# A change to a kernel

A Trainium2 kernel in raw Bass. Each change is traced through the code before it is run; then its result is given, and at the end why.

## The inputs

From the reference program:

~~~python
kernel_name = 'mk_flamingo_gated_d2_seqx_r8_715ac1'
~~~

The reference program's inputs, by name, type and shape:

~~~text
x: float32 [8, 128, 256]
ctx_2048: float32 [8, 128, 256]
g_xattn: float32 [2]
g_ffn: float32 [2]
L0_xattn_Wq: float32 [256, 256]
L0_xattn_bq: float32 [256]
L0_xattn_Wk: float32 [256, 256]
L0_xattn_bk: float32 [256]
L0_xattn_Wv: float32 [256, 256]
L0_xattn_bv: float32 [256]
L0_xattn_Wo: float32 [256, 256]
L0_xattn_bo: float32 [256]
L0_ffn_router_w: float32 [256, 8]
L0_ffn_gate_w: float32 [8, 256, 512]
L0_ffn_up_w: float32 [8, 256, 512]
L0_ffn_down_w: float32 [8, 512, 256]
L1_xattn_q_w: float32 [256, 256]
L1_xattn_q_b: float32 [256]
L1_xattn_k_w: float32 [256, 256]
L1_xattn_k_b: float32 [256]
L1_xattn_v_w: float32 [256, 256]
L1_xattn_v_b: float32 [256]
L1_xattn_k_img_w: float32 [256, 256]
L1_xattn_k_img_b: float32 [256]
L1_xattn_v_img_w: float32 [256, 256]
L1_xattn_v_img_b: float32 [256]
L1_xattn_o_w: float32 [256, 256]
L1_xattn_o_b: float32 [256]
L1_xattn_norm_q_w: float32 [256]
L1_xattn_norm_k_w: float32 [256]
L1_xattn_norm_k_img_w: float32 [256]
L1_ffn_ln1_w: float32 [256]
L1_ffn_ln2_w: float32 [256]
L1_ffn_wq: float32 [256, 2048]
L1_ffn_wk: float32 [256, 2048]
L1_ffn_wv: float32 [256, 2048]
L1_ffn_wo: float32 [2048, 256]
L1_ffn_gate_w: float32 [16, 256]
L1_ffn_eg_w: float32 [16, 176, 256]
L1_ffn_eu_w: float32 [16, 176, 256]
L1_ffn_ed_w: float32 [16, 256, 176]
L1_ffn_sg_w: float32 [352, 256]
L1_ffn_su_w: float32 [352, 256]
L1_ffn_sd_w: float32 [256, 352]
~~~

## The kernel

This version passes the check below. Parts that the changes do not touch are left out, as marked.

~~~python
from contextlib import ExitStack
import concourse.bass as bass
from concourse import mybir
F32 = mybir.dt.float32
F32R = mybir.dt.float32r
BF16 = mybir.dt.bfloat16
ALU = mybir.AluOpType
ACT = mybir.ActivationFunctionType
AX = mybir.AxisListType
B, S, D = 8, 128, 256
P = 128
T = B * S
C = D // P
XH, XD = 16, 16
# ... lines 15 to 24 left out
class Chain:
    def __init__(self, eng, sem):
        self.eng, self.sem, self.base, self.n = eng, sem, 0, 0
    def link(self, ins):
        self.n += 1
        ins.then_inc(self.sem, 1)
        self.eng.wait_ge(self.sem, self.base + self.n)
    def leave(self, start, steps, count):
        assert self.n == steps, (self.n, steps)
        self.base, self.n = start + count * steps, 0
def after(eng, sem, n):
    if isinstance(n, int) and n <= 0:
        return
    eng.wait_ge(sem, n)
def build(nc, ctx_d, x_d, wx_d, vec_d, gate_d, rw0_d, rw1_d, moe0_d, moe1_d, attn_d, out_d):
    stack = ExitStack()
    with stack:
        def sb(name, shape, dt=F32, where=None):
            return (where or stack).enter_context(nc.sbuf_tensor(name, shape, dt))
        def sem(name):
# ... lines 45 to 54 stand in the diff
        ident = sb("ident", [P, P])
        identb = sb("identb", [P, P], BF16)
        zeros = sb("zeros", [P, 512], F32R)
# ... lines 58 to 63 left out
        Z = sb("Z", [P, B, D])
# ... lines 65 to 68 left out
        mhalf = sb("mhalf", [P, B])
        kms = sb("kms", [P, 4])
        def vec(name):
# ... lines 72 to 96 stand in the diff
        rows = 3 * 32
        sel = sb("sel", [rows, J0 * P], BF16, f)
# ... lines 99 to 136 left out
        sums = sb("sums", [P, B], where=g)
        rsum = sb("rsum", [P, B], where=g)
        causal = sb("causal", [P, S], where=g)
# ... lines 140 to 148 stand in the diff
        phase_end = sem("phase_end")
# ... lines 150 to 169 stand in the diff
                s.t_done = sem(f"f{n}_t_done")
                s.thi = sem(f"f{n}_thi")
# ... lines 172 to 195 left out
        xs = [Xs(0), Xs(1)]
# ... lines 197 to 203 left out
        def pool_wait(pool, sm_, n):
            after(pool, sm_, n)
            if not isinstance(n, int):
                pool.sem_inc(pool_turns, 1)
        def barrier(eng, k):
            eng.drain().then_inc(phase_end, 1)
            eng.wait_ge(phase_end, 5 * k)
        def three(pe, out, wh_, wl_, xh_, xl_, first, last, **kw):
# ... lines 212 to 376 stand in the diff
            for b in range(B):
                i = nc.vector.bn_stats(st[:, b, :], src[:, b, :])
            ch.link(i)
# ... lines 380 to 382 left out
            nc.vector.tensor_scalar(ms[:, :].unsqueeze(2), mv[:, :, 1:2], LN_EPS, None, ALU.add).then_inc(stats_done, 1)
# ... lines 384 to 386 left out
        def power(pool, use):
            pool.wait_ge(stats_done, use)
            nc.gpsimd.tensor_tensor(rstd[:, :], ms[:, :], mhalf[:, :], ALU.pow).then_inc(rstd_done, 1)
        def xattn_dve(dve, L, ch):
# ... lines 391 to 514 stand in the diff
                after(pe, lo_done, b - 1)
                for c in range(C):
                    m = nc.tensor.transpose(PS[:, b % 2, c * P:(c + 1) * P], src[b % 2][:, c * P:(c + 1) * P], ident[:, :])
                m.then_inc(done, 1)
        def columns_act(act, done, hi_done):
            for b in range(B):
                act.wait_ge(done, b + 1)
                nc.scalar.activation(tTh[:, :, b * S:(b + 1) * S], PS[:, b % 2, 0:D].rearrange("p (c s) -> p c s", c=C), ACT.Copy).then_inc(hi_done, 1)
        def columns_lo(dve, b, hi_done, lo_done):
            dve.wait_ge(hi_done, b + 1)
            split_lo(tTl[:, :, b * S:(b + 1) * S], PS[:, b % 2, 0:D].rearrange("p (c s) -> p c s", c=C), tTh[:, :, b * S:(b + 1) * S]).then_inc(lo_done, 1)
        def route_pe(pe, L):
            s = fs[L]
            lo_, hi_ = (0, E0) if L == 0 else (E0, E0 + E1)
            n = hi_ - lo_
            pe.wait_ge(rw_split, 2)
# ... lines 531 to 548 left out
        def route_dve(dve, L, ch):
# ... lines 550 to 556 left out
            scores = PS[:, 2, 0:B * E1].rearrange("p (b e) -> p b e", e=E1)[:, :, 0:n]
# ... lines 558 to 587 left out
            src = cw[:, :, 0:full]
            for part in range(3):
# ... lines 590 to 595 left out
                src = cr[:, :, 0:full]
# ... lines 597 to 611 left out
        def experts_pe(pe, L, J):
# ... lines 613 to 615 left out
            def down(u, half, par):
                pe.wait_ge(s.lo_done, u + 1)
                for c in range(C):
                    w0 = 2 * D + c * P
                    m = three(pe, acc(half, c), wh[par][:, w0:w0 + P], wl[par][:, w0:w0 + P], hhh[half][:, :], hhl[half][:, :], False, False, skip_group_check=True)
                m.then_inc(s.d_done, 1)
            def tile(j, par, cnt):
                pe.wait_ge(s.w_split, 3 * j + 3)
                for half in range(2):
                    u = 2 * j + half
                    t0 = half * HALF
                    for mat, bank, done, free in ((0, 0, s.g_done, s.silu_done), (1, 1, s.u_done, s.a_done)):
                        after(pe, free, u)
                        for c in range(C):
                            w0 = mat * D + c * P
# ... lines 631 to 668 left out
        def experts_pool(pool, L, J, start=0):
# ... lines 670 to 697 left out
        PRE_RING, PER_RING, PER_HI = 6, 12, 10
        def attn_pe(pe):
            def use(r):
                after(pe, ring_free, r - 3)
            def proj(h, par, which, half, r, si):
                use(r)
                pe.wait_ge(aw_split, 4 * h + 2)
                w, bank = which * D, PS[:, si % 4, :]
                if which < 2:
                    for c in range(C):
                        m = three(pe, bank, ah[par][:, w + c * P:w + (c + 1) * P], al[par][:, w + c * P:w + (c + 1) * P],
                                  tTh[:, c, half * HALF:(half + 1) * HALF], tTl[:, c, half * HALF:(half + 1) * HALF], c == 0, c == C - 1)
                else:
                    for t in range(4):
                        t0 = half * HALF + t * S
                        for c in range(C):
                            m = three(pe, bank[:, t * S:(t + 1) * S], tTh[:, c, t0:t0 + S], tTl[:, c, t0:t0 + S],
                                      ah[par][:, w + c * P:w + (c + 1) * P], al[par][:, w + c * P:w + (c + 1) * P], c == 0, c == C - 1)
                m.then_inc(ring_done, 1)
# ... lines 717 to 722 left out
            def wo(h, par):
                pe.wait_ge(aw_split, 4 * h + 4)
                for half in range(2):
                    for c in range(C):
                        w0 = 3 * D + c * P
# ... lines 728 to 773 left out
        def attn_act(act):
            def hi(dst, half, r, si):
                act.wait_ge(ring_done, r + 1)
                nc.scalar.activation(dst[:, half * HALF:(half + 1) * HALF], PS[:, si % 4, :], ACT.Copy).then_inc(ahi_done, 1)
            def exps(h, half):
                act.wait_ge(masked, 2 * h + half + 1)
                for t in range(4):
                    b = 4 * half + t
                    nc.scalar.activation(sm[:, b, :], sm[:, b, :], ACT.Exp, bias=nmx[:, b:b + 1], scale=AD ** -0.5,
                                         accum_out=sums[:, b:b + 1]).then_inc(aexp_done, 1)
# ... lines 784 to 812 left out
        def attn_dve(dve, ch):
            v = nc.vector
            def lo(h_, l_, half, hc, si):
                dve.wait_ge(ahi_done, hc)
                a0 = half * HALF
                split_lo(l_[:, a0:a0 + HALF], PS[:, si % 4, :], h_[:, a0:a0 + HALF]).then_inc(ring_free, 1)
            def mask(h, half, r, si):
                dve.wait_ge(ring_done, r + 1)
                part = sm[:, 4 * half:4 * half + 4, :]
# ... lines 822 to 827 left out
            def norm(h, half):
                dve.wait_ge(aexp_done, 8 * h + 4 * half + 4)
                part = sm[:, 4 * half:4 * half + 4, :]
                r4 = rsum[:, 4 * half:4 * half + 4]
                ch.link(v.reciprocal(r4, sums[:, 4 * half:4 * half + 4]))
                v.tensor_tensor(part, part, r4.unsqueeze(2).broadcast_to([P, 4, S]), ALU.mult).then_inc(norm_done, 1)
            def head(h, par, last):
                r, si, n = PRE_RING + h * PER_RING, PRE_RING, 1 - par
                hc = PRE_RING + h * PER_HI
                if last:
# ... lines 838 to 841 left out
                    at, vt, hc = 2, 4, hc - 4
# ... lines 843 to 888 left out
        def attn_sp(sp):
            def head(h, par, src):
                after(sp, aw_split, 4 * h - 4)
                sp.dma_start(araw[par][:, :], src).then_inc(aw_in[par], 16)
            head(0, 0, attn_d[0])
            head(1, 1, attn_d[1])
            with sp.Fori(1, AH // 2) as i:
                for par in range(2):
                    head(2 * i + par, par, attn_d[bass.ds(2 * i + par, 1), :, :].rearrange("a p n -> (a p) n"))
        Js = (J0, J1)
        Is = (I0, I1)
# ... lines 900 to 916 stand in the diff
            experts_sp(sp, 1, J1, moe1_d)
            for b in range(B):
                sp.wait_ge(fs[1].tile_out, b + 1)
                sp.dma_start(out_d[b], X[:, b, :]).then_inc(out_done, 16)
            sp.wait_ge(out_done, 16 * B)
        @block.gpsimd
        def _(pool):
# ... lines 924 to 942 stand in the diff
            gp.tensor_tensor(rwl[:, :, :], rw[:, :, :], rwh[:, :, :].bitcast(F32), ALU.subtract).then_inc(rw_split, 1)
            barrier(pool, 1)
            for L in range(2):
# ... lines 946 to 952 stand in the diff
                        v = sel[32 * part:32 * part + 32, 0:J * P]
                        i = gp.affine_select(out=v, in_=v, compare_op=ALU.is_ge, fill=0.0, base=base,
                                             pattern=[[sign, J * P]], channel_multiplier=-sign * I)
                    i.then_inc(pool_chain, 1)
                    pool.wait_ge(pool_chain, k + step + 1)
                experts_pool(pool, L, J)
                if L == 0:
                    barrier(pool, 2)
                    xattn_pool(pool, 1)
                    barrier(pool, 3)
# ... lines 963 to 969 stand in the diff
                    barrier(pool, 4)
        @block.scalar
# ... lines 972 to 977 stand in the diff
            route_act(act, 0)
            experts_act(act, 0, J0)
# ... lines 980 to 985 left out
            for half in range(2):
                for c in range(C):
                    act.wait_ge(wo_done, AH + 1)
                    nc.scalar.activation(ayT[:, c, half * HALF:(half + 1) * HALF], acc(half, c), ACT.Copy).then_inc(ay_out, 1)
# ... lines 990 to 995 left out
        def _(pe):
# ... lines 997 to 1018 left out
            rows_pe(pe, fs[1].y_out, fs[1].yt_done, fs[1].y_free)
        @block.vector
        def _(dve):
            v = nc.vector
            ch = Chain(dve, dve_chain)
            ch.link(v.memset(zeros[:, :].bitcast(F32), 0.0))
            ch.link(v.memset(mhalf[:, :], -0.5))
            for i in range(2):
                ch.link(v.memset(v17[i][:, :, :], 1.0))
            for e in range(E0):
                ch.link(v.memset(rank8[:, e:e + 1], float(E0 - e)))
            dve.wait_ge(x_in, 16)
            dve.wait_ge(vec_in, 64)
            dve.wait_ge(tg_done, 1)
            xattn_dve(dve, 0, ch)
            barrier(dve, 1)
            def normed(b, s_n, s_hi, s_lo, make):
# ... lines 1036 to 1059 left out
            def row_scales(use, tmp):
                for b in range(B):
                    scale = mean_square(Z[:, b, :], tmp[:, :], ms[:, b:b + 1])
                    if b < B - 1:
                        ch.link(scale)
                scale.then_inc(stats_done, 1)
                dve.wait_ge(rstd_done, use)
            def scaled(out, b, weight):
                return v.scalar_tensor_tensor(out=out[b % 2][:, :], in0=Z[:, b, :], scalar=rstd[:, b:b + 1], in1=vec(weight), op0=ALU.mult, op1=ALU.mult)
            row_scales(5, gjunk)
# ... lines 1070 to 1076 stand in the diff
                v.tensor_tensor(Z[:, b, :], PS[:, b % 2, 0:D], Z[:, b, :], ALU.add).then_inc(ay_free, 1)
            dve.wait_ge(ay_free, B)
# ... lines 1079 to 1081 left out
            for b in range(B):
                after(dve, s.t_done, b - 1)
                normed(b, s.n_done, s.thi, s.tlo, lambda b: scaled(fxn, b, "ln2").then_inc(s.n_done, 1))
            route_dve(dve, 1, ch)
            experts_dve(dve, 1, J1)
            for b in range(B):
                dve.wait_ge(s.yt_done, b + 1)
                v.tensor_tensor(Z[:, b, :], PS[:, b % 2, 0:D], Z[:, b, :], ALU.add).then_inc(s.y_free, 1)
                dve.wait_ge(s.y_free, b + 1)
                v.scalar_tensor_tensor(out=X[:, b, :], in0=Z[:, b, :], scalar=tg[:, 3:4], in1=X[:, b, :], op0=ALU.mult, op1=ALU.add).then_inc(s.tile_out, 1)
def kernel(**inputs):
# ... lines 1093 to 1100 left out
    def expert_tiles(gate, up, down, J):
        pad = ((0, J * P - gate.shape[0]), (0, 0))
        g, u, d = (np.pad(m, pad) for m in (gate, up, down))
        cols = [m.reshape(J, P, C, P).transpose(0, 3, 2, 1).reshape(J, P, D) for m in (g, u)]
        return np.concatenate(cols + [d.reshape(J, P, D)], axis=2)
    def rows_of(w):
# ... lines 1107 to 1113 stand in the diff
        "vec": np.concatenate([a[k] for k in (
            "L0_xattn_bk", "L0_xattn_bv", "L0_xattn_bq", "L0_xattn_bo", "L1_xattn_k_img_b", "L1_xattn_v_img_b",
# ... lines 1116 to 1131 left out
~~~

## The check

Each version is built for the chip and then run in the instruction-level simulator with its race detector on. The run must end, and the outputs must be finite and agree with the reference within bounds. A version can fail by a data race, a semaphore race, a deadlock, NaN or inf, wrong values, a read of memory that it has not written, or a refusal by the build. The simulator fills memory that was never written with NaN and refuses most reads of bytes that still belong to an earlier tile.

## Change 1, to the kernel above

~~~diff
--- before.py
+++ after.py
@@ -45,10 +45,8 @@
             return stack.enter_context(nc.semaphore(name))
         PS = stack.enter_context(nc.psum_tensor("PS", [P, 8, 512], F32))
         X = sb("X", [P, B, D])
-        ctxT = sb("ctxT", [P, B, C, S])
-        WXraw = sb("WXraw", [P, C, 4 * D])
-        WXh = [sb(f"WXh{i}", [P, C, 4 * D], F32R) for i in range(2)]
-        WXl = [sb(f"WXl{i}", [P, C, 4 * D], F32R) for i in range(2)]
+        WX = [sb(f"WX{i}", [P, C, 4 * D]) for i in range(2)]
+        halves = sb("halves", [P, 2])
         vecs = sb("vecs", [P, len(VEC), D])
         gates = sb("gates", [P, 4])
         tg = sb("tg", [P, 4])
@@ -72,25 +70,20 @@
             return vecs[:, VEC.index(name), :]
         a = ExitStack()
         xn = sb("xn", [P, D], where=a)
-        xTh = sb("xTh", [P, C, S], F32R, a)
-        xTl = sb("xTl", [P, C, S], F32R, a)
-        cTh = sb("cTh", [P, C, S], F32R, a)
-        cTl = sb("cTl", [P, C, S], F32R, a)
-        ks = sb("ks", [P, D], where=a)
+        xT = sb("xT", [P, C, S], where=a)
+        cT = [sb(f"cT{i}", [P, C, S], where=a) for i in range(2)]
+        kvs = sb("kvs", [P, 2 * D], where=a)
         qs = sb("qs", [P, D], where=a)
         junk = sb("junk", [P, D], where=a)
         v17 = [sb(f"v17_{i}", [P, XH, XD + 1], where=a) for i in range(2)]
-        k4 = sb("k4", [P, XH, 2, 2, XD], F32R, a)
-        q4 = sb("q4", [P, XH, 2, 2, XD], F32R, a)
-        kT4 = [sb(f"kT4_{i}", [P, XH // 2, S], F32R, a) for i in range(2)]
-        qT4 = [sb(f"qT4_{i}", [P, XH // 2, S], F32R, a) for i in range(2)]
-        prob = sb("prob", [P, XH, S], where=a)
+        k2T = [sb(f"k2T{i}", [P, C, 2, S], where=a) for i in range(2)]
+        qT = [sb(f"qT{i}", [P, C, S], where=a) for i in range(2)]
+        prob = [sb(f"prob{i}", [P, XH, S], where=a) for i in range(2)]
         probT = sb("probT", [P, XH, S], where=a)
         mx = sb("mx", [P, XH], where=a)
         rden = sb("rden", [P, XH], where=a)
         cx = sb("cx", [P, XH, XD], where=a)
-        cxTh = sb("cxTh", [P, C, S], F32R, a)
-        cxTl = sb("cxTl", [P, C, S], F32R, a)
+        cxT = sb("cxT", [P, C, S], where=a)
         otmp = sb("otmp", [P, D], where=a)
         a.close()
         f = ExitStack()
@@ -140,9 +133,8 @@
         gxn = [sb(f"gxn{i}", [P, D], where=g) for i in range(2)]
         gjunk = sb("gjunk", [P, D], where=g)
         g.close()
-        x_in, ctx_in, vec_in, out_done = sem("x_in"), sem("ctx_in"), sem("vec_in"), sem("out_done")
-        wx_in = [sem("wx_in0"), sem("wx_in1")]
-        wx_split = sem("wx_split")
+        x_in, vec_in, out_done = sem("x_in"), sem("vec_in"), sem("out_done")
+        wx_in = sem("wx_in")
         const_done, tg_done, rw_split = sem("const_done"), sem("tg_done"), sem("rw_split")
         pool_turns, stats_done, rstd_done = sem("pool_turns"), sem("stats_done"), sem("rstd_done")
         dve_chain, pool_chain = sem("dve_chain"), sem("pool_chain")
@@ -150,20 +142,20 @@
         class Xs:
             def __init__(s, n):
                 s.ln_done = sem(f"x{n}_ln_done")
-                s.ctx_split = sem(f"x{n}_ctx_split")
                 s.small_done = sem(f"x{n}_small_done")
-                s.small_free = sem(f"x{n}_small_free")
-                s.hi_done = sem(f"x{n}_hi_done")
+                s.act_free = sem(f"x{n}_act_free")
+                s.dve_free = sem(f"x{n}_dve_free")
                 s.tr_done = sem(f"x{n}_tr_done")
                 s.tr_free = sem(f"x{n}_tr_free")
                 s.k_ready = sem(f"x{n}_k_ready")
                 s.q_ready = sem(f"x{n}_q_ready")
-                s.heads_split = sem(f"x{n}_heads_split")
+                s.v_ready = sem(f"x{n}_v_ready")
+                s.normed = sem(f"x{n}_normed")
+                s.pool_steps = sem(f"x{n}_pool_steps")
                 s.scores_done = sem(f"x{n}_scores_done")
                 s.sub_done = sem(f"x{n}_sub_done")
                 s.exp_done = sem(f"x{n}_exp_done")
-                s.k_biased = sem(f"x{n}_k_biased")
-                s.pool_steps = sem(f"x{n}_pool_steps")
+                s.ctx_in = [sem(f"x{n}_ctx_in{i}") for i in range(2)]
         class Fs:
             def __init__(s, n):
                 s.n_done = sem(f"f{n}_n_done")
@@ -212,165 +204,162 @@
             nc.tensor.matmul(out, wh_, xh_, start=first, stop=False, **kw)
             nc.tensor.matmul(out, wh_, xl_, start=False, stop=False, **kw)
             return nc.tensor.matmul(out, wl_, xh_, start=False, stop=last, **kw)
-        PRE_SMALL, PER_SMALL, PRE_TR, PER_TR = 6, 6, 4, 8
+        PRE_SMALL, PER_SMALL, PRE_A, PER_A, PRE_D, PER_D = 8, 7, 4, 3, 4, 4
         LOOPED = B - 2
+        def head_of(slot):
+            return slot // 2 % 2 * 8 + slot // 4 * 2 + slot % 2
+        def counts(n, par):
+            if isinstance(n, int) and n == B - 1:
+                k = PRE_SMALL + LOOPED * PER_SMALL + 3
+                return k, k, PRE_A + PER_A * LOOPED + 1, PRE_D + PER_D * LOOPED + 2
+            k = PRE_SMALL + n * PER_SMALL
+            return k, PRE_SMALL + par * PER_SMALL, PRE_A + n * PER_A, PRE_D + n * PER_D
         def small(i):
             return PS[:, 6 + i % 2, :]
-        def small_n(n):
-            if not isinstance(n, int) or n < LOOPED:
-                return PRE_SMALL + n * PER_SMALL, PRE_SMALL
-            k = PRE_SMALL + LOOPED * PER_SMALL + 3 * (n - LOOPED)
-            return k, k
         def xattn_pe(pe, L):
             s = xs[L]
-            wH, wL = WXh[L], WXl[L]
-            def small_use(k, si):
-                after(pe, s.small_free, k - 1)
-            def t1(b, k, si):
-                small_use(k, si)
+            W = WX[L]
+            def t1(b, si):
                 pe.wait_ge(s.ln_done, b + 1)
                 for c in range(C):
                     m = nc.tensor.transpose(small(si)[:, c * P:(c + 1) * P], xn[:, c * P:(c + 1) * P], ident[:, :])
                 m.then_inc(s.small_done, 1)
-            def kv(b, k, si):
-                small_use(k, si)
-                pe.wait_ge(s.ctx_split, 2 * b + 2)
+            def proj(cols, w0, n, si):
                 for c in range(C):
-                    m = three(pe, small(si)[:, :], cTh[:, c, :], cTl[:, c, :], wH[:, c, 0:512], wL[:, c, 0:512], c == 0, c == C - 1)
+                    m = nc.tensor.matmul(small(si)[:, 0:n], cols[:, c, :], W[:, c, w0:w0 + n], start=(c == 0), stop=(c == C - 1))
                 m.then_inc(s.small_done, 1)
-            def proj(lh, ll, col, k, si):
-                for c in range(C):
-                    m = three(pe, small(si)[:, 0:D], lh[:, c, :], ll[:, c, :], wH[:, c, col:col + D], wL[:, c, col:col + D], c == 0, c == C - 1)
+            def kv(b, par, loads, si):
+                pe.wait_ge(s.ctx_in[par], 16 * loads)
+                proj(cT[par], 0, 2 * D, si)
+            def t2(b, si):
+                if L:
+                    pe.wait_ge(s.normed, 2 * b + 2)
+                for i, src in enumerate((kvs, qs)):
+                    for c in range(C):
+                        m = nc.tensor.transpose(small(si)[:, (2 * i + c) * P:(2 * i + c + 1) * P], src[:, c * P:(c + 1) * P], ident[:, :])
                 m.then_inc(s.small_done, 1)
-            def q(b, k, si, t1_k):
-                small_use(k, si)
-                pe.wait_ge(s.small_free, t1_k + 1)
-                proj(xTh, xTl, 2 * D, k, si)
-            def t2(b, r):
-                for part, (src, need) in enumerate(((k4, 2), (q4, 4))):
-                    pe.wait_ge(s.heads_split, 4 * b + need)
-                    v = src[:, :, :, :, :].rearrange("p h a b d -> p (h a b d)").bitcast(F32)
-                    for half in range(2):
-                        i = 2 * part + half
-                        after(pe, s.tr_free, r + i - 1)
-                        for t in range(4):
-                            m = nc.tensor.transpose(PS[:, 4 + i % 2, t * P:(t + 1) * P], v[:, (4 * half + t) * P:(4 * half + t + 1) * P], ident[:, :])
-                        m.then_inc(s.tr_done, 1)
-            def scores(b, par, r):
+            def scores(b, par):
                 after(pe, s.sub_done, 2 * b)
-                pe.wait_ge(s.tr_free, r + 4)
                 for gq in range(2):
-                    for t in range(4):
-                        for half in range(2):
-                            h0 = 64 * half
-                            m = nc.tensor.matmul(PS[:, 2 * gq + half, t * P:(t + 1) * P], qT4[par][h0:h0 + 64, 4 * gq + t, :],
-                                                 kT4[par][h0:h0 + 64, 4 * gq + t, :], start=True, stop=True)
+                    for m_ in range(2):
+                        for j in (2 * gq, 2 * gq + 1):
+                            m = nc.tensor.matmul(PS[:, j, m_ * 2 * S:(m_ + 1) * 2 * S], qT[par][32 * j:32 * j + 32, m_, :],
+                                                 k2T[par][32 * j:32 * j + 32, m_, :, :], start=True, stop=True)
                     m.then_inc(s.scores_done, 1)
-            def pt(n, r):
+            def pt(n, par):
                 for i in range(4):
                     if i % 2 == 0:
                         pe.wait_ge(s.exp_done, 2 * n + i // 2 + 1)
-                    after(pe, s.tr_free, r + i - 1)
+                    if i >= 2:
+                        pe.wait_ge(s.tr_free, 4 * n + i - 1)
                     for t in range(4):
-                        m = nc.tensor.transpose(PS[:, 4 + i % 2, t * P:(t + 1) * P], prob[:, 4 * i + t, :], ident[:, :])
+                        m = nc.tensor.transpose(PS[:, 4 + i % 2, t * P:(t + 1) * P], prob[par][:, 4 * i + t, :], ident[:, :])
                     m.then_inc(s.tr_done, 1)
-            def pv(n, par, k, si, r):
-                small_use(k, si)
-                pe.wait_ge(s.tr_free, r + 4)
+            def pv(n, par, si):
+                pe.wait_ge(s.tr_free, 4 * n + 4)
+                pe.wait_ge(s.v_ready, n + 1)
                 o = small(si)[:, 0:XH * (XD + 1)].rearrange("p (h d) -> p h d", d=XD + 1)
                 for slot in range(XH):
                     h = head_of(slot)
                     m = nc.tensor.matmul(o[:, h, :], probT[:, slot, :], v17[par][:, h, :], start=True, stop=True)
                 m.then_inc(s.small_done, 1)
-            def t3(n, k, si):
-                small_use(k, si)
-                pe.wait_ge(s.small_free, k)
+            def t3(si):
                 for c in range(C):
                     m = nc.tensor.transpose(small(si)[:, c * P:(c + 1) * P], cx[:, :, :].rearrange("p h d -> p (h d)")[:, c * P:(c + 1) * P], ident[:, :])
                 m.then_inc(s.small_done, 1)
-            def o(n, k, si, t3_k):
-                small_use(k, si)
-                pe.wait_ge(s.small_free, t3_k + 1)
-                proj(cxTh, cxTl, 3 * D, k, si)
-            def sequence(n, par, nxt, far):
-                k, si = small_n(n)
-                r = PRE_TR + n * PER_TR
-                pt(n, r)
-                if nxt:
-                    t2(n + 1, r + 4)
-                pv(n, par, k, si, r)
-                if nxt:
-                    scores(n + 1, 1 - par, r + 4)
-                t3(n, k + 1, si + 1)
+            def sequence(n, par, loads):
+                k, si, a, d = counts(n, par)
+                far = loads is not None
+                if not (isinstance(n, int) and n == B - 1):
+                    pe.wait_ge(s.act_free, a)
+                    scores(n + 1, 1 - par)
                 if far:
-                    t1(n + 2, k + 2, si + 2)
-                    kv(n + 2, k + 3, si + 3)
-                    o(n, k + 4, si + 4, k + 1)
-                    q(n + 2, k + 5, si + 5, k + 2)
+                    t1(n + 2, si)
+                    pe.wait_ge(s.dve_free, d)
+                    kv(n + 2, par, loads, si + 1)
+                    pe.wait_ge(s.act_free, a + 1)
+                    proj(xT, 2 * D, D, si + 2)
+                    pe.wait_ge(s.dve_free, d + 1)
+                    si, a, d = si + 3, a + 1, d + 2
                 else:
-                    o(n, k + 2, si + 2, k + 1)
-            pe.wait_ge(wx_split, 2 * L + 2)
-            t1(0, 0, 0)
-            kv(0, 1, 1)
-            t1(1, 2, 2)
-            q(0, 3, 3, 0)
-            kv(1, 4, 4)
-            q(1, 5, 5, 2)
-            t2(0, 0)
-            scores(0, 0, 0)
+                    pe.wait_ge(s.act_free, a)
+                    pe.wait_ge(s.dve_free, d)
+                pt(n, par)
+                pv(n, par, si)
+                if far:
+                    pe.wait_ge(s.dve_free, d)
+                    t2(n + 2, si + 1)
+                    si, a = si + 1, a + 1
+                pe.wait_ge(s.dve_free, d + 1)
+                t3(si + 1)
+                pe.wait_ge(s.act_free, a + 1)
+                proj(cxT, 3 * D, D, si + 2)
+            pe.wait_ge(wx_in, 32)
+            t1(0, 0)
+            kv(0, 0, 1, 1)
+            pe.wait_ge(s.act_free, 1)
+            proj(xT, 2 * D, D, 2)
+            pe.wait_ge(s.dve_free, 2)
+            t2(0, 3)
+            t1(1, 4)
+            pe.wait_ge(s.act_free, 2)
+            kv(1, 1, 1, 5)
+            pe.wait_ge(s.act_free, 3)
+            proj(xT, 2 * D, D, 6)
+            pe.wait_ge(s.dve_free, 4)
+            t2(1, 7)
+            scores(0, 0)
             with pe.Fori(0, LOOPED // 2) as i:
-                n = 2 * i
-                sequence(n, 0, True, True)
-                sequence(n + 1, 1, True, True)
-            sequence(LOOPED, 0, True, False)
-            sequence(LOOPED + 1, 1, False, False)
-        def head_of(slot):
-            gq, half, t = slot // 8, slot // 4 % 2, slot % 4
-            return 2 * (4 * gq + t) + half
+                sequence(2 * i, 0, i + 2)
+                sequence(2 * i + 1, 1, i + 2)
+            sequence(LOOPED, 0, None)
+            sequence(LOOPED + 1, 1, None)
         def split_lo(lo, src, hi):
             return nc.vector.tensor_tensor(lo, src, hi.bitcast(F32), ALU.subtract)
         def xattn_act(act, L):
             s = xs[L]
-            def hi(k, si, dst, wait_q=None):
+            def copy_cols(si, k, dst):
                 act.wait_ge(s.small_done, k + 1)
-                if wait_q is not None:
-                    act.wait_ge(s.small_done, wait_q + 1)
-                nc.scalar.activation(dst[:, :, :].rearrange("p c s -> p (c s)"), small(si)[:, 0:D], ACT.Copy).then_inc(s.hi_done, 1)
-            def t2(b, par, r):
-                for i, dst in enumerate((kT4, kT4, qT4, qT4)):
-                    act.wait_ge(s.tr_done, r + i + 1)
-                    d = dst[par][:, 4 * (i % 2):4 * (i % 2) + 4, :].rearrange("p t s -> p (t s)")
-                    nc.scalar.activation(d, PS[:, 4 + i % 2, :], ACT.Copy).then_inc(s.tr_free, 1)
-            def exps(b):
+                nc.scalar.activation(dst[:, :, :].rearrange("p c s -> p (c s)"), small(si)[:, 0:D], ACT.Copy).then_inc(s.act_free, 1)
+            def t2(si, k, par):
+                act.wait_ge(s.small_done, k + 1)
+                kc = small(si)[:, 0:D].rearrange("p (c s) -> p c s", c=C)
+                for half in range(2):
+                    nc.scalar.activation(k2T[par][:, :, half, :], kc, ACT.Copy, scale=halves[:, half:half + 1])
+                nc.scalar.activation(qT[par][:, :, :].rearrange("p c s -> p (c s)"), small(si)[:, D:2 * D], ACT.Copy).then_inc(s.act_free, 1)
+            def exps(b, par, gq):
+                act.wait_ge(s.sub_done, 2 * b + gq + 1)
+                pr_ = prob[par][:, 8 * gq:8 * gq + 8, :]
+                nc.scalar.activation(pr_, pr_, ACT.Exp, scale=XD ** -0.5).then_inc(s.exp_done, 1)
+            def pt(n, i):
+                act.wait_ge(s.tr_done, 4 * n + i + 1)
+                nc.scalar.activation(probT[:, 4 * i:4 * i + 4, :].rearrange("p t s -> p (t s)"), PS[:, 4 + i % 2, :], ACT.Copy).then_inc(s.tr_free, 1)
+            def sequence(n, par, far):
+                k, si, _, _ = counts(n, par)
+                more = not (isinstance(n, int) and n == B - 1)
+                if far:
+                    copy_cols(si, k, xT)
+                    k, si = k + 3, si + 3
                 for gq in range(2):
-                    act.wait_ge(s.sub_done, 2 * b + gq + 1)
-                    pr_ = prob[:, 8 * gq:8 * gq + 8, :]
-                    nc.scalar.activation(pr_, pr_, ACT.Exp, scale=XD ** -0.5).then_inc(s.exp_done, 1)
-            def pt(n, r):
-                for i in range(4):
-                    act.wait_ge(s.tr_done, r + i + 1)
-                    nc.scalar.activation(probT[:, 4 * i:4 * i + 4, :].rearrange("p t s -> p (t s)"), PS[:, 4 + i % 2, :], ACT.Copy).then_inc(s.tr_free, 1)
-            def sequence(n, par, nxt, far):
-                k, si = small_n(n)
-                r = PRE_TR + n * PER_TR
-                pt(n, r)
-                if nxt:
-                    t2(n + 1, 1 - par, r + 4)
-                hi(k + 1, si + 1, cxTh)
+                    if more:
+                        exps(n + 1, 1 - par, gq)
+                    pt(n, 2 * gq)
+                    pt(n, 2 * gq + 1)
                 if far:
-                    hi(k + 2, si + 2, xTh)
-                if nxt:
-                    exps(n + 1)
-            hi(0, 0, xTh)
-            hi(2, 2, xTh, wait_q=3)
-            t2(0, 0, 0)
-            exps(0)
+                    t2(si + 1, k + 1, par)
+                    k, si = k + 1, si + 1
+                copy_cols(si + 1, k + 1, cxT)
+            copy_cols(0, 0, xT)
+            t2(3, 3, 0)
+            copy_cols(4, 4, xT)
+            t2(7, 7, 1)
+            exps(0, 0, 0)
+            exps(0, 0, 1)
             with act.Fori(0, LOOPED // 2) as i:
-                n = 2 * i
-                sequence(n, 0, True, True)
-                sequence(n + 1, 1, True, True)
-            sequence(LOOPED, 0, True, False)
-            sequence(LOOPED + 1, 1, False, False)
+                sequence(2 * i, 0, True)
+                sequence(2 * i + 1, 1, True)
+            sequence(LOOPED, 0, False)
+            sequence(LOOPED + 1, 1, False)
         def mean_square(src, tmp, dst):
             return nc.vector.tensor_tensor_reduce(out=tmp, in0=src, in1=src, scale=1.0 / D, scalar=RMS_EPS, op0=ALU.mult, op1=ALU.add, accum_out=dst)
         def ln_stats(dve, ch, src, use):
@@ -391,124 +380,112 @@
             s = xs[L]
             def ln(b):
                 nc.vector.tensor_scalar(xn[:, :], X[:, b, :], mv[:, bass.ds(b, 1), 0], rstd[:, bass.ds(b, 1)], ALU.subtract, ALU.mult).then_inc(s.ln_done, 1)
-            def lo(k, si, hi_count, h_, l_):
-                dve.wait_ge(s.hi_done, hi_count)
-                split_lo(l_[:, :, :].rearrange("p c s -> p (c s)"), small(si)[:, 0:D], h_[:, :, :].rearrange("p c s -> p (c s)")).then_inc(s.small_free, 1)
-            def kv(b, par, k, si):
+            def kv(b, si, k, d):
                 dve.wait_ge(s.small_done, k + 1)
-                after(dve, s.heads_split, 4 * b)
-                keys = nc.vector.tensor_tensor(ks[:, :], small(si)[:, 0:D], vec(f"bk{L}"), ALU.add)
-                keys.then_inc((s.k_ready, s.k_biased)[L], 1)
-                nc.vector.tensor_tensor(v17[par][:, :, 0:XD], small(si)[:, D:2 * D].rearrange("p (h d) -> p h d", d=XD),
-                                        vec(f"bv{L}").rearrange("p (h d) -> p h d", d=XD), ALU.add).then_inc(s.small_free, 1)
+                after(dve, s.v_ready, b)
+                nc.vector.tensor_tensor(kvs[:, :], small(si)[:, :], vecs[:, 4 * L:4 * L + 2, :].rearrange("p a d -> p (a d)"), ALU.add).then_inc(s.dve_free, 1)
                 if L:
-                    dve.wait_ge(s.k_biased, b + 1)
-                    mean_square(ks[:, :], junk[:, :], kms[:, 0:1]).then_inc(s.k_ready, 1)
-            def q(b, k, si):
+                    dve.wait_ge(s.dve_free, d + 1)
+                    mean_square(kvs[:, 0:D], junk[:, :], kms[:, 0:1]).then_inc(s.k_ready, 1)
+            def q(b, si, k, d):
                 dve.wait_ge(s.small_done, k + 1)
-                nc.vector.tensor_tensor(qs[:, :], small(si)[:, 0:D], vec(f"bq{L}"), ALU.add).then_inc(s.small_free, 1)
+                nc.vector.tensor_tensor(qs[:, :], small(si)[:, 0:D], vec(f"bq{L}"), ALU.add).then_inc(s.dve_free, 1)
                 if L:
-                    dve.wait_ge(s.small_free, k + 1)
+                    dve.wait_ge(s.dve_free, d + 1)
+                    dve.wait_ge(s.k_ready, b + 1)
                     mean_square(qs[:, :], junk[:, :], kms[:, 1:2]).then_inc(s.q_ready, 1)
-            def softmax(b):
+            def softmax(b, par):
                 for gq in range(2):
                     dve.wait_ge(s.scores_done, 2 * b + gq + 1)
                     sc = PS[:, 2 * gq:2 * gq + 2, :].rearrange("p a (t s) -> p (a t) s", s=S)
                     m8 = mx[:, 8 * gq:8 * gq + 8]
                     ch.link(nc.vector.tensor_reduce(m8, sc, AX.X, ALU.max))
-                    nc.vector.tensor_tensor(prob[:, 8 * gq:8 * gq + 8, :], sc, m8.unsqueeze(2).broadcast_to([P, 8, S]), ALU.subtract).then_inc(s.sub_done, 1)
-            def pv(n, k, si):
+                    nc.vector.tensor_tensor(prob[par][:, 8 * gq:8 * gq + 8, :], sc, m8.unsqueeze(2).broadcast_to([P, 8, S]), ALU.subtract).then_inc(s.sub_done, 1)
+            def pv(si, k):
                 dve.wait_ge(s.small_done, k + 1)
                 o = small(si)[:, 0:XH * (XD + 1)].rearrange("p (h d) -> p h d", d=XD + 1)
                 ch.link(nc.vector.reciprocal(rden[:, :].unsqueeze(2), o[:, :, XD:XD + 1]))
-                nc.vector.tensor_tensor(cx[:, :, :], o[:, :, 0:XD], rden[:, :].unsqueeze(2).broadcast_to([P, XH, XD]), ALU.mult).then_inc(s.small_free, 1)
-            def o(n, k, si):
+                nc.vector.tensor_tensor(cx[:, :, :], o[:, :, 0:XD], rden[:, :].unsqueeze(2).broadcast_to([P, XH, XD]), ALU.mult).then_inc(s.dve_free, 1)
+            def o(n, si, k, d):
                 dve.wait_ge(s.small_done, k + 1)
-                nc.vector.tensor_tensor(otmp[:, :], small(si)[:, 0:D], vec(f"bo{L}"), ALU.add).then_inc(s.small_free, 1)
-                dve.wait_ge(s.small_free, k + 1)
+                nc.vector.tensor_tensor(otmp[:, :], small(si)[:, 0:D], vec(f"bo{L}"), ALU.add).then_inc(s.dve_free, 1)
+                dve.wait_ge(s.dve_free, d + 1)
                 ch.link(nc.vector.scalar_tensor_tensor(out=X[:, n, :], in0=otmp[:, :], scalar=tg[:, L:L + 1], in1=X[:, n, :], op0=ALU.mult, op1=ALU.add))
-            def sequence(n, par, nxt, far, more):
-                k, si = small_n(n)
-                hc = 2 + 2 * n if (not isinstance(n, int) or n < LOOPED) else 2 + 2 * LOOPED + (n - LOOPED)
-                pv(n, k, si)
-                lo(k + 1, si + 1, hc + 1, cxTh, cxTl)
+            def sequence(n, par, far, more):
+                k, si, _, d = counts(n, par)
+                if not (isinstance(n, int) and n == B - 1):
+                    softmax(n + 1, 1 - par)
                 if far:
-                    lo(k + 2, si + 2, hc + 2, xTh, xTl)
-                if nxt:
-                    softmax(n + 1)
-                if far:
-                    kv(n + 2, par, k + 3, si + 3)
-                    o(n, k + 4, si + 4)
-                    q(n + 2, k + 5, si + 5)
+                    kv(n + 2, si + 1, k + 1, d)
+                    q(n + 2, si + 2, k + 2, d + 1)
                     if more:
                         ln(n + 3)
+                    pv(si + 3, k + 3)
+                    o(n, si + 6, k + 6, d + 3)
                 else:
-                    o(n, k + 2, si + 2)
+                    pv(si, k)
+                    o(n, si + 2, k + 2, d + 1)
             ln_stats(dve, ch, X, 1 + 2 * L)
             ln(0)
-            dve.wait_ge(s.small_done, 1)
-            lo(0, 0, 1, xTh, xTl)
+            kv(0, 1, 1, 0)
+            q(0, 2, 2, 1)
             ln(1)
-            kv(0, 0, 1, 1)
-            dve.wait_ge(s.small_done, 4)
-            lo(2, 2, 2, xTh, xTl)
-            q(0, 3, 3)
-            kv(1, 1, 4, 4)
-            q(1, 5, 5)
-            softmax(0)
+            kv(1, 5, 5, 2)
+            q(1, 6, 6, 3)
             ln(2)
-            start = ch.base + ch.n
-            steps = 8
-            with dve.Fori(0, (LOOPED - 2) // 2) as i:
-                n = 2 * i
+            softmax(0, 0)
+            start, steps = ch.base + ch.n, 8
+            with dve.Fori(0, LOOPED // 2 - 1) as i:
                 ch.base, ch.n = start + i * steps, 0
-                sequence(n, 0, True, True, True)
-                sequence(n + 1, 1, True, True, True)
+                sequence(2 * i, 0, True, True)
+                sequence(2 * i + 1, 1, True, True)
             ch.leave(start, steps, LOOPED // 2 - 1)
-            sequence(LOOPED - 2, 0, True, True, True)
-            sequence(LOOPED - 1, 1, True, True, False)
-            sequence(LOOPED, 0, True, False, False)
-            sequence(LOOPED + 1, 1, False, False, False)
+            sequence(LOOPED - 2, 0, True, True)
+            sequence(LOOPED - 1, 1, True, False)
+            sequence(LOOPED, 0, False, False)
+            sequence(LOOPED + 1, 1, False, False)
         def xattn_pool(pool, L):
             s = xs[L]
-            def ctx_part(b):
-                if isinstance(b, int) and b == 0:
-                    pool_wait(pool, ctx_in, 16)
-                else:
-                    pool_wait(pool, s.k_ready, b)
-                nc.gpsimd.tensor_copy(cTh[:, :, :], ctxT[:, b, :, :]).then_inc(s.ctx_split, 1)
-                pool_wait(pool, s.ctx_split, 2 * b + 1)
-                nc.gpsimd.tensor_tensor(cTl[:, :, :], ctxT[:, b, :, :], cTh[:, :, :].bitcast(F32), ALU.subtract).then_inc(s.ctx_split, 1)
-            def heads(b, r):
-                pool_wait(pool, s.tr_done, r)
-                for src, dst, ready, j, pat in ((ks, k4, s.k_ready, 0, "k"), (qs, q4, s.q_ready, 2, "q")):
-                    if L or pat == "k":
-                        pool_wait(pool, ready, b + 1)
-                    else:
-                        pool_wait(pool, s.small_free, 4 if isinstance(b, int) and b == 0 else PER_SMALL * b)
-                    if L:
-                        c0, w = ("k", "q").index(pat), vec(("nk1", "nq1")[("k", "q").index(pat)])
-                        nc.gpsimd.tensor_tensor(kms[:, c0 + 2:c0 + 3], kms[:, c0:c0 + 1], mhalf[:, 0:1], ALU.pow).then_inc(s.pool_steps, 1)
-                        pool_wait(pool, s.pool_steps, 6 * b + 3 * c0 + 1)
-                        nc.gpsimd.tensor_scalar(src[:, :], src[:, :], kms[:, c0 + 2:c0 + 3], None, ALU.mult).then_inc(s.pool_steps, 1)
-                        pool_wait(pool, s.pool_steps, 6 * b + 3 * c0 + 2)
-                        nc.gpsimd.tensor_tensor(src[:, :], src[:, :], w, ALU.mult).then_inc(s.pool_steps, 1)
-                        pool_wait(pool, s.pool_steps, 6 * b + 3 * c0 + 3)
-                    v = src[:, :].rearrange("p (h d) -> p h d", d=XD).unsqueeze(2).broadcast_to([P, XH, 2, XD])
-                    hi_, lo_ = (dst[:, :, :, 0, :], dst[:, :, :, 1, :]) if pat == "k" else (dst[:, :, 0, :, :], dst[:, :, 1, :, :])
-                    nc.gpsimd.tensor_copy(hi_, v).then_inc(s.heads_split, 1)
-                    pool_wait(pool, s.heads_split, 4 * b + j + 1)
-                    nc.gpsimd.tensor_tensor(lo_, v, hi_.bitcast(F32), ALU.subtract).then_inc(s.heads_split, 1)
+            def norm(b, part, src, ready):
+                base = 6 * b + 3 * part
+                pool_wait(pool, ready, b + 1)
+                nc.gpsimd.tensor_tensor(kms[:, part + 2:part + 3], kms[:, part:part + 1], mhalf[:, 0:1], ALU.pow).then_inc(s.pool_steps, 1)
+                pool_wait(pool, s.pool_steps, base + 1)
+                nc.gpsimd.tensor_scalar(src, src, kms[:, part + 2:part + 3], None, ALU.mult).then_inc(s.pool_steps, 1)
+                pool_wait(pool, s.pool_steps, base + 2)
+                nc.gpsimd.tensor_tensor(src, src, vec(("nk1", "nq1")[part]), ALU.mult).then_inc(s.normed, 1)
+                pool.sem_inc(s.pool_steps, 1)
+            def sequence(b, par, kv_read, pv_done):
+                pool_wait(pool, s.dve_free, kv_read)
+                if L:
+                    norm(b, 0, kvs[:, 0:D], s.k_ready)
+                if pv_done is not None:
+                    pool_wait(pool, s.small_done, pv_done)
+                nc.gpsimd.tensor_copy(v17[par][:, :, 0:XD], kvs[:, D:2 * D].rearrange("p (h d) -> p h d", d=XD)).then_inc(s.v_ready, 1)
+                if L:
+                    norm(b, 1, qs[:, :], s.q_ready)
             power(pool, 1 + 2 * L)
-            ctx_part(0)
-            ctx_part(1)
-            heads(0, 0)
-            heads(1, 4)
-            ctx_part(2)
-            with pool.Fori(2, B - 1) as b:
-                heads(b, PRE_TR + (b - 1) * PER_TR)
-                ctx_part(b + 1)
-            heads(B - 1, PRE_TR + (B - 2) * PER_TR)
+            sequence(0, 0, 1, None)
+            sequence(1, 1, 3, None)
+            with pool.Fori(0, LOOPED // 2) as i:
+                for par in range(2):
+                    n = 2 * i + par
+                    sequence(n + 2, par, PRE_D + PER_D * n + 1, PRE_SMALL + PER_SMALL * n + 4)
+        def xattn_sp(sp, L):
+            s = xs[L]
+            def load(par, src):
+                sp.dma_start(cT[par][:, :, :], src).then_inc(s.ctx_in[par], 16)
+            load(0, ctx_d[0])
+            load(1, ctx_d[1])
+            sp.wait_ge(s.small_done, 2)
+            load(0, ctx_d[2])
+            sp.wait_ge(s.small_done, 6)
+            load(1, ctx_d[3])
+            with sp.Fori(0, LOOPED // 2 - 1) as i:
+                for par in range(2):
+                    n = 2 * i + par
+                    sp.wait_ge(s.small_done, PRE_SMALL + PER_SMALL * n + 2)
+                    load(par, ctx_d[bass.ds(n + 4, 1), :, :, :].rearrange("a p c s -> (a p) c s"))
         def columns_pe(pe, src, ready, done, lo_done):
             for b in range(B):
                 pe.wait_ge(ready, b + 1)
@@ -900,17 +877,17 @@
         @block.sync
         def _(sp):
             sp.dma_start(X[:, :, :], x_d.rearrange("b s d -> s b d")).then_inc(x_in, 16)
-            sp.dma_start(WXraw[:, :, :], wx_d[0]).then_inc(wx_in[0], 16)
-            sp.dma_start(ctxT[:, :, :, :], ctx_d).then_inc(ctx_in, 16)
+            for L in range(2):
+                sp.dma_start(WX[L][:, :, :], wx_d[L]).then_inc(wx_in, 16)
             sp.dma_start(vecs[:, :, :].rearrange("p a d -> p (a d)"), vec_d.partition_broadcast(P)).then_inc(vec_in, 16)
             sp.dma_start(gates[:, :], gate_d.partition_broadcast(P)).then_inc(vec_in, 16)
             sp.dma_start(rw[:, :, 0:E0], rw0_d).then_inc(vec_in, 16)
             sp.dma_start(rw[:, :, E0:E0 + E1], rw1_d).then_inc(vec_in, 16)
-            sp.wait_ge(wx_split, 2)
-            sp.dma_start(WXraw[:, :, :], wx_d[1]).then_inc(wx_in[1], 16)
+            xattn_sp(sp, 0)
             barrier(sp, 1)
             experts_sp(sp, 0, J0, moe0_d)
             barrier(sp, 2)
+            xattn_sp(sp, 1)
             barrier(sp, 3)
             attn_sp(sp)
             barrier(sp, 4)
@@ -924,19 +901,18 @@
             gp = nc.gpsimd
             gp.memset(ident[:, :], 0.0).then_inc(pool_chain, 1)
             gp.memset(identb[:, :], 0.0).then_inc(pool_chain, 1)
-            pool.wait_ge(pool_chain, 2)
+            gp.memset(halves[:, :], 1.0).then_inc(pool_chain, 1)
+            pool.wait_ge(pool_chain, 3)
             for m in (ident, identb):
                 gp.affine_select(out=m[:, :], in_=m[:, :], compare_op=ALU.not_equal, fill=1.0, base=0,
                                  pattern=[[-1, P]], channel_multiplier=1).then_inc(const_done, 1)
-            pool.wait_ge(wx_in[0], 16)
-            for L in range(2):
-                if L:
-                    pool.wait_ge(wx_in[1], 16)
-                gp.tensor_copy(WXh[L][:, :, :], WXraw[:, :, :]).then_inc(wx_split, 1)
-                pool.wait_ge(wx_split, 2 * L + 1)
-                gp.tensor_tensor(WXl[L][:, :, :], WXraw[:, :, :], WXh[L][:, :, :].bitcast(F32), ALU.subtract).then_inc(wx_split, 1)
-                if L == 0:
-                    xattn_pool(pool, 0)
+            for j in range(4):
+                first = halves[32 * j:32 * j + 32, 0:1]
+                i = gp.affine_select(out=first, in_=first, compare_op=ALU.is_ge, fill=0.0, base=XD - 1, pattern=[[0, 1]], channel_multiplier=-1)
+                i.then_inc(const_done, 1)
+            pool.wait_ge(const_done, 6)
+            gp.tensor_scalar(halves[:, 1:2], halves[:, 0:1], -1.0, 1.0, ALU.mult, ALU.add).then_inc(const_done, 1)
+            xattn_pool(pool, 0)
             pool.wait_ge(vec_in, 64)
             gp.tensor_copy(rwh[:, :, :], rw[:, :, :]).then_inc(rw_split, 1)
             pool.wait_ge(rw_split, 1)
@@ -946,7 +922,7 @@
                 power(pool, 2 + 4 * L)
                 n, I, J = (E0, E1 + 2)[L], Is[L], Js[L]
                 gp.memset(sel[:, :], 1.0).then_inc(pool_chain, 1)
-                k = 3 + L * 3
+                k = 4 + L * 3
                 pool.wait_ge(pool_chain, k)
                 for step, (base, sign) in enumerate(((0, 1), (I - 1, -1))):
                     for part in range(3):
@@ -963,7 +939,7 @@
                     power(pool, 4)
                     power(pool, 5)
                     gp.memset(causal[:, :], 0.0).then_inc(const_done, 1)
-                    pool.wait_ge(const_done, 3)
+                    pool.wait_ge(const_done, 8)
                     gp.affine_select(out=causal[:, :], in_=causal[:, :], compare_op=ALU.is_ge, fill=NEG, base=0,
                                      pattern=[[-1, S]], channel_multiplier=1).then_inc(const_done, 1)
                     attn_pool(pool)
@@ -972,6 +948,7 @@
         def _(act):
             act.wait_ge(vec_in, 64)
             nc.scalar.activation(tg[:, :], gates[:, :], ACT.Tanh).then_inc(tg_done, 1)
+            act.wait_ge(const_done, 7)
             xattn_act(act, 0)
             barrier(act, 1)
             columns_act(act, fs[0].t_done, fs[0].thi)
@@ -1070,7 +1047,7 @@
             for b in range(B):
                 after(dve, t_done, b - 1)
                 normed(b, n_done, thi_done, tlo_done, lambda b: scaled(gxn, b, "ln1").then_inc(n_done, 1))
-            dve.wait_ge(const_done, 4)
+            dve.wait_ge(const_done, 9)
             attn_dve(dve, ch)
             for b in range(B):
                 dve.wait_ge(ayt_done, b + 1)
@@ -1107,7 +1084,7 @@
         return w.transpose(0, 2, 1).reshape(-1, D)
     heads = [a["L1_ffn_" + k].reshape(C, P, AH, AD).transpose(2, 1, 0, 3).reshape(AH, P, D) for k in ("wq", "wk", "wv")]
     arrays = {
-        "ctx": a["ctx_2048"].transpose(2, 0, 1).reshape(C, P, B, S).transpose(1, 2, 0, 3),
+        "ctx": a["ctx_2048"].transpose(2, 0, 1).reshape(C, P, B, S).transpose(2, 1, 0, 3),
         "x": a["x"],
         "wx": np.stack([cross(*(a["L0_xattn_" + k] for k in ("Wk", "Wv", "Wq", "Wo"))),
                         cross(*(a["L1_xattn_" + k] for k in ("k_img_w", "v_img_w", "q_w", "o_w")))]),
~~~

### Trace

1. Hunks in order.
- SBUF: `ctxT`, `WXraw`, `WXh/WXl` go; `WX[2]` fp32 and `halves` [P,2] come.
- Scope `a`: hi/lo tiles go; new `xT`, `cT[2]`, `kvs`, `k2T[2]`, `qT[2]`, `prob[2]`, `cxT`.
- Semaphores: one `wx_in`; per layer `act_free`, `dve_free`, `v_ready`, `normed`, `ctx_in[2]`.
- `xattn_pe/act/dve/pool` rewritten; `xattn_sp` new; banks 0-3 scores, 4-5 `pt`, 6-7 `small`.
- SP: both `WX` loads, `xattn_sp` calls.
- Pool: `halves`, `k = 4 + L * 3`, `const_done` 8; ACT waits 7; DVE waits 9.
- Host: `ctx` becomes [B,P,C,S].

2. `const_done`: ident 2, four `halves` selects give 6, `tensor_scalar` 7, causal memset 8, select 9. The waits 6, 7, 8, 9 agree. `pool_chain`: three memsets, `sel` memset 4, so k=4; L=1: 4+3=7. The PE body (997-1018) is left out, so its ident wait is not traced.

3. `wx_in`: two DMAs, PE waits for 32, the full total. `ctx_in[par]`: one DMA in flight per slot; load ctx2 follows `small_done` 2 (kv0 read `cT[0]`), ctx3 follows 6; n=0 waits 10, PE's kv(2) being small op 9. Loads 1,1,2,2,3,3,4,4 match `loads = i+2`.

4. Counts. PE prologue small ops 0-7; per far sequence t1 k, kv k+1, q k+2, pv k+3, t2 k+4, t3 k+5, o k+6: 7. ACT prologue 4, per sequence xT, t2, cxT: 3. DVE prologue 4, per sequence kv, q, pv, o: 4. n=6: k=50, si=8, same parity; a=22, d=28. n=7: k=53, a=23, d=30; pv bank 7 last read by ACT cxT (23), t3 bank 6 last read by DVE o (30). Consistent. Chain: softmax 2, pv 1, o 1 = 4 per sequence, 8 per trip.

5. Prologue banks. op0 bank 6 read by ACT (act 1); op2 waits act 1. op3 t2 bank 7 waits dve 2. op4 t1(1) bank 6 follows dve 2. op5 waits act 2. op6 waits act 3, op7 dve 4. `xn`: `ln(1)` follows q(0)'s wait on `small_done` 3, after t1(0). `xT` second copy waits `small_done` 5, after op2. Clean.

6. Does `v17` lose its writer order? Before, DVE both memset `v17` to 1.0 and wrote the values. Now pool writes after `dve_free` 1, which follows the linked memsets. For L=1 the ones column XD must survive scope `f` or be written again; the L=1 DVE call and the lines before it are left out. The old layout had the same need, but the offset of `v17` in scope `a` changed; the printed lines do not decide this.

7. `kvs`: DVE kv(b) waits `v_ready` b, so pool's copy of b-1 is done. Does PE t2(b-1) finish reading `kvs`? kv(b) waits small k+2, later than t2(b-1) in PE order; matmuls complete in order. With L=1: pool's norm(0) of `kvs[:,0:D]` precedes the copy on pool, with `normed` not waited on by DVE; but t2(b-1) waited `normed` 2b and DVE waits PE after it. `qs` likewise. t2 reads only `kvs[:,0:D]`. `kms[:,0]` rewrite also follows t2. `junk` write in kv(b) after q(b-1)'s write: q(b-1) `q_ready` → pool → `normed` → PE → DVE. Ordered.

8. Pool `norm`: `pool.sem_inc(s.pool_steps, 1)` is a sequencer increment after the third op. b=0, part 0: pow gives 1, wait 1, scalar gives 2, wait 2, sem_inc gives 3 in sequencer order before the next pow is issued. Part 1 base 3: wait 4 can only be met by the pow. Each wait has a single meeting increment. The pow of part 1 writes `kms[:,3]`, untouched by the in-flight op. pow of b+1 part 0 rewrites `kms[:,2]` after waited reads. `normed` waits are even totals, both increments from pool.

9. Pool against PE: v17[par] for n+2 waits `small_done` 8+7n+4, pv(n) done. PE t2(n+2) for L=1 waits `normed` 2n+6, needing pool copy (after pv(n), already issued) and `q_ready`. No cycle. pv(n) waits `v_ready` n+1. DVE kv(n+2) waits `v_ready` n+2: pool item n+1 needs pv(n-1). Available.

10. Deadlock trace n=0. PE: act 4, scores(1) waits `sub_done` 2 (softmax(0), DVE prologue end, after ln(2)). ln(2) writes `xn` after q(1) wait small 7, after t1(1). t1(2) into bank 6: last reader DVE q(1), dve 4 waited. kv into bank 7 after act 4. q proj after act 5. pt waits `exp_done` 1,2: ACT prologue. ACT sequence: copy xT, exps(1,gq0) waits `sub_done` 3, DVE softmax(1) first in its sequence. pt(0,0). Progress holds.

11. `pt` banks 4/5 for i<2 have no `tr_free` wait: previous pv waited `tr_free` 4n. `probT` rewrite by ACT follows `tr_done`, after pv(n-1) on PE. `prob[1-par]` written by softmax(n+1): last readers pt(n-1) precede scores(n+1) on PE. `qT/k2T[par]` rewritten by t2(n+2) after scores(n) finished. Steady state t1(n+2): si parity. n=1: si=15, bank 7; previous use t3(0) op13 bank 7, read by ACT cxT, act 7 = a. kv op16 bank 6 after o(0), dve 8 = d. pv op k+3 after kv read, d+1. t2 waits d+2 (q read). t3 waits d+3 (pv, `cx`). o op k+6 waits original a+3, covering t2 and cxT. `ln(n+3)` follows q's wait. `mx` rewrite: read by the sub of the previous softmax, later linked ops lie between. Sound.

12. Scores operands. `qT[par][32*j:32*j+32]`, rows 0/32/64/96, output all partitions of bank j. The Trainium skill, "TensorE: Matmul & The Clock Gate", allows row tiles at 0/32/64/96, and each row tile has its own bank. Two `start=True, stop=True` single matmuls share a bank at disjoint columns; data stays. The same page's remark on quadrant 3 concerns column groups. Moving 256 columns, fp32 both sides. Within gq the row tiles differ in bank; gq1 uses banks 2,3.

13. Head map. Transposed block c=m_, partitions 32j.. hold heads 8m_+2j and +1. `halves[:,0]`: XD-1-p ≥ 0 keeps 1 for the first 16, if p counts from the slice start, as the `sel` selects at `32*part` with a fixed base require. slot = 4j+2m_+half; `head_of` gives (slot//2%2)*8+(slot//4)*2+slot%2 = 8m_+2j+half. Matches. Bias `vecs[4L:4L+2]` is bk,bv by the host order. fp32 matmul keeps precision.

14. Prologue scores(0): it reads `qT[0]`, `k2T[0]`, written by ACT t2(3) as act 2, waited. Does `counts(n)` with loop register work: `si` static from `par`. Yes. For L=0 t2(b) needs only dve counts, waited; concurrent pool read of `kvs` is a read.

15. Same-engine ACT: exps in place after `sub_done`. DVE q: `qs` write then `mean_square` waits d+1. DVE o writes `X[:,n]` while `ln` reads other b. `otmp` linked. `rden` rewrite after o's wait on d+1 past pv's mult. Space shrinks in `stack` by 28 KiB; scope `a` is near the old size.

16. No certain fault appears. The riskiest new accesses are the bank-parity reuse in `sequence`, closed by `pe.wait_ge(s.act_free, a)` and `pe.wait_ge(s.dve_free, d)`, and the row-96 operand. The forecast is a pass.

Verdict before the run: it passes the check (chance of passing: 57 in 100).

### Result

The version failed with a data race.

~~~text
RaceCondition: Serialization hazard (Pool instruction with Q7 core 2 reading SBUF partitions 32-47 then Pool instruction with Q7 core 0 reading SBUF partitions 32-47): the earlier instruction is Pool instruction #10 and engine Pool is only synchronized with Pool instructions through #7 when the current instruction issues; two Q7 cores both reading, or both writing, the same 16 SBUF partitions at the same time can corrupt data and hang the Pool engine (seen on trn2 hardware). Make the Pool engine wait for the earlier instruction's completion before it issues the current one.
Earlier instruction:
I-280 :  PL TensorScalarAffineSelect out=[dt.bfloat16@identb_set:[[128, 128], [1, 128]]] in=[R[Pool_val_1065353216_281], dt.bfloat16@identb_set:[[128, 128], [1, 128]]] base=0 pattern=[[-1, 128]] channel_multiplier=1 compare_op=AluOpType.not_equal fill_value=nan  update:S[const_done]++1
Current instruction:
I-284 :  PL TensorScalarAffineSelect out=[dt.float32@halves_set+64:[[2, 32], [1, 1]]] in=[R[Pool_zero], dt.float32@halves_set+64:[[2, 32], [1, 1]]] base=15 pattern=[[0, 1]] channel_multiplier=-1 compare_op=AluOpType.is_ge fill_value=nan  update:S[const_done]++1
~~~

## Trying a fix

The message pairs Pool #10, the `affine_select` on `identb`, with the select on `halves_set+64`. `halves` has two columns, so +64 is partition 32, which is j = 1. Cores are counted from the operand's start: `identb` starts at 0, so core 2 reads 32-47; `halves[32:64]` starts at 32, so core 0 reads 32-47. The pool waited only for the memsets (`pool_chain` 3); synchronization reaches #7. The change's new loop over `j` set this off. This repair has both identity selects complete before the loop, by a wait for `const_done` 2. One wait suffices: slices of different `j` share no partitions, and the wait for 6 already guards the full-height `tensor_scalar`. The `sel` selects already wait on their memset and on each step.

~~~diff
--- before.py
+++ after.py
@@ -907,4 +907,5 @@
                 gp.affine_select(out=m[:, :], in_=m[:, :], compare_op=ALU.not_equal, fill=1.0, base=0,
                                  pattern=[[-1, P]], channel_multiplier=1).then_inc(const_done, 1)
+            pool.wait_ge(const_done, 2)
             for j in range(4):
                 first = halves[32 * j:32 * j + 32, 0:1]
~~~

At the new wait exactly two `const_done` increments are outstanding or done, so it can pass and holds the sliced selects behind both identity selects. The totals 6, 7, 8 and 9 stay. The new increments come after the two that a PE wait for the identity likely counts. The risk is a second fault further on, since the run stopped in the setup: the rewritten attention schedule, the row-96 operands and the `v17` ones in layer 1 are untested. Chance of passing: 72 in 100.

The patched version passed the check.

The run confirms the missing wait as the fault; the patched version was not run on a chip. The patch is a cure and keeps the whole change. It gives up the overlap of the two identity selects with the `halves` selects, even for j = 0, whose slice starts at partition 0 and needed no wait. The forecast's PE wait for the identity is a guess at left-out lines.

## Why change 1 failed

The deciding rule comes from the message: two Q7 cores must not both read, or both write, the same 16 partitions at once, here even in different tensors; it reports corruption and hangs on trn2. The Trainium skill, "GPSIMD Engine Reference", agrees that consecutive Pool instructions are no barrier. Before the change, full-height operations starting at partition 0 followed the identity selects, so each core kept its own partitions.

The trace in hindsight. Step 2 visited these lines but only counted: "ident 2, four `halves` selects give 6". It treated agreeing semaphore totals as safety. It never asked what ordered the new selects against their Pool neighbours.

Step 13 returned to them for values alone: "if p counts from the slice start, as the `sel` selects at `32*part` with a fixed base require". It borrowed the `sel` idiom without comparing its waits. The printed code shows the difference: `pool.wait_ge(pool_chain, k)` stands directly before the loop of sliced `sel` selects, while nothing stands between the `identb` select and the `halves` loop. Step 15 checked same-engine neighbours for ACT and DVE only. Step 16 then says "No certain fault appears", which is false, and neither of the riskiest accesses that it names is the one that failed.

Step 15's sizes are also off. `stack` goes from 48 KiB (`ctxT` 8, `WXraw` 8, `WXh` and `WXl` 32) to 16 KiB plus 8 bytes, about 32 KiB less, not 28. Scope `a` shrinks by about 11 KiB. Step 6 says that the offset of `v17` in scope `a` changed, but 8 KiB stand before it in both versions. The trace named no second fault, and the patched version shows none in the check.

To carry over. When a change adds a GpSimd compute instruction, compare the start partitions of its operands with those of the Pool instructions before and after it. Where different starts let two Q7 cores both read, or both write, the same 16 partitions, check that Pool waits for the earlier instruction's completion before it issues the later one, even when they touch different tensors. Where an idiom is copied from passing code, compare the waits around it.
